# A change to a kernel

A Trainium2 kernel in raw Bass. Each change is traced through the code before it is run; then its result is given, and at the end why.

## The inputs

From the reference program:

~~~python
kernel_name = 'mk_vit_tower_d4_tok_img1024_r4_005dec'
~~~

The reference program's inputs, by name, type and shape:

~~~text
x: float32 [4, 512, 256, 4]
L0_tok_weight: float32 [256, 4]
L0_tok_weighted_sum: float32 [256, 256]
L0_attn_Wq: float32 [256, 256]
L0_attn_bq: float32 [256]
L0_attn_Wk: float32 [256, 256]
L0_attn_bk: float32 [256]
L0_attn_Wv: float32 [256, 256]
L0_attn_bv: float32 [256]
L0_attn_Wo: float32 [256, 256]
L0_attn_bo: float32 [256]
L0_attn_Wks: float32 [256]
L0_attn_bks: float32 []
L0_ffn_w_gate: float32 [768, 256]
L0_ffn_w_up: float32 [768, 256]
L0_ffn_w_down: float32 [256, 768]
L1_attn_wq: float32 [256, 256]
L1_attn_bq: float32 [256]
L1_attn_wk: float32 [256, 256]
L1_attn_bk: float32 [256]
L1_attn_wv: float32 [256, 256]
L1_attn_bv: float32 [256]
L1_attn_wo: float32 [256, 256]
L1_attn_bo: float32 [256]
L1_attn_gamma: float32 [256]
L1_attn_beta: float32 [256]
L1_attn_pe: float32 [1, 1250, 256]
L1_ffn_sim_matrix: float32 [256, 16]
L1_ffn_gates: float32 [16]
L1_ffn_q_proj: float32 [16, 256, 64]
L1_ffn_k_proj: float32 [16, 256, 64]
L1_ffn_v_proj: float32 [16, 256, 64]
L1_ffn_o_proj: float32 [16, 64, 256]
L2_attn_W_spin: float32 [256, 256]
L2_attn_b_spin: float32 [256]
L2_attn_W_global: float32 [256, 256]
L2_attn_W_J: float32 [256, 256]
L2_attn_beta: float32 [1]
L2_ffn_w_gate: float32 [704, 256]
L2_ffn_w_up: float32 [704, 256]
L2_ffn_w_down: float32 [256, 704]
L3_attn_qkv_w: float32 [256, 768]
L3_attn_qkv_b: float32 [768]
L3_attn_out_w: float32 [256, 256]
L3_attn_out_b: float32 [256]
L3_attn_g_attn: float32 [256]
L3_attn_b_attn: float32 [256]
L3_attn_g1: float32 [256]
L3_attn_b1: float32 [256]
L3_attn_g2: float32 [256]
L3_attn_b2: float32 [256]
L3_attn_w_ctx: float32 [256, 256]
L3_attn_w_x: float32 [256, 256]
L3_attn_b_inl: float32 [256]
L3_attn_ff_w1: float32 [256, 1024]
L3_attn_ff_b1: float32 [1024]
L3_attn_ff_w2: float32 [1024, 256]
L3_attn_ff_b2: float32 [256]
L3_ffn_attn_mask: bool [1024, 1024]
L3_ffn_Wg: float32 [256, 16]
L3_ffn_Wq: float32 [16, 256, 64]
L3_ffn_bq: float32 [16, 64]
L3_ffn_Wkv: float32 [16, 256, 128]
L3_ffn_bkv: float32 [16, 128]
L3_ffn_Wo: float32 [16, 64, 256]
L3_ffn_bo: float32 [256]
L3_ffn_ln_g: float32 [256]
L3_ffn_ln_b: float32 [256]
~~~

## The kernel

This version passes the check below. Parts that the changes do not touch are left out, as marked.

~~~python
from contextlib import ExitStack, contextmanager
import numpy as np
import concourse.bass as bass
import concourse.mybir as mybir
# ... lines 5 to 10 stand in the diff
ds = bass.ds
P = 128
B, T, C = 4, 512, 256
N = B * T
NT = N // P
CT = C // P
TPB = T // P
H, D = 16, 16
GH = 4
NG = H // GH
PARTS = 6
LN_EPS = 1e-5
NEG = -1e30
MAGIC = 12582912.0
class Core:
# ... lines 26 to 29 left out
    def load(self, eng, dst, name, sem, pattern=None, **sizes):
# ... lines 31 to 33 left out
        eng.dma_start(dst, src).then_inc(sem, 16)
# ... lines 35 to 41 left out
def stage(k, name, sems, buffers=(), psum=()):
# ... lines 43 to 45 left out
    with ExitStack() as ctx:
        bufs = {b: ctx.enter_context(nc.sbuf_tensor(f"{name}_{b}", [P, cols], dt)) for b, cols, dt in buffers}
        s = Stage(**mine, **bufs)
        s.ps = ctx.enter_context(nc.psum_tensor(f"{name}_ps", [P, 8, 512], F32))
        s.block = ctx.enter_context(nc.Block())
# ... lines 51 to 54 left out
def clear_retired(k, pool):
    for x in k.to_clear:
        pool.sem_clear(x)
class Chain:
    def __init__(self, eng, sem, per_pass=0):
        self.eng, self.sem, self.per_pass, self.n, self.base, self.offset = eng, sem, per_pass, 0, 0, 0
    def loop(self, per_pass):
        self.offset, self.per_pass = self.n, per_pass
    def start(self, i):
        self.base, self.n = i * self.per_pass + self.offset, 0
    def end(self):
        assert self.n == self.per_pass, (self.n, self.per_pass)
# ... lines 67 to 71 left out
    def link(self, ins):
        self.mark(ins)
        self.settle()
def copy_rows(ap, n):
    return ap.rearrange("p (a b) -> p a b", b=n)
class ConstantMaker:
# ... lines 78 to 83 left out
        ch = Chain(pool, s["c_pool"])
# ... lines 85 to 116 left out
    def vector(self, dve):
        nc, c, s = self.k.nc, self.c, self.s
        ch = Chain(dve, s["c_dve"])
        dve.wait_ge(s["c_made"], 1)
        nc.vector.tensor_copy(c.identb[:, :], c.ident[:, :]).then_inc(s["c_col"], 1)
# ... lines 122 to 162 left out
        def _(pool):
            clear_retired(k, pool)
            pool.wait_ge(s["w"], 32)
            nc.gpsimd.partition_broadcast(s["wd"][:, :], s["wd"][0:1, :], P).then_inc(s["wb"], 1)
            pool.wait_ge(s["wb"], 1)
            maker.gpsimd(pool)
# ... lines 169 to 207 left out
def attention(k, c, name, h, src, pre, w, out_mode, mask, x=None, ctx_out=None):
    nc = k.nc
    with ExitStack() as ctx:
        def sb(n, cols, dt=F32):
            return ctx.enter_context(nc.sbuf_tensor(f"{name}_{n}", [P, cols], dt))
# ... lines 213 to 223 left out
def attention_project(k, c, name, src, pre, w, scratch, v, ksr, x):
# ... lines 225 to 231 left out
    with stage(k, name, sems, bufs) as s:
        xn = [s["xnb"][:, i * G4:(i + 1) * G4] for i in range(2)]
        xf = [s["xfb"][:, i * CT * T:(i + 1) * CT * T] for i in range(2)]
        part = [[t_[:, i * 4 * T:(i + 1) * 4 * T] for t_ in (s["hib"], s["midb"], s["lob"])] for i in range(2)]
        V_BANKS = (4, 5, 7)
        @s.block.gpsimd
        def _(pool):
            clear_retired(k, pool)
            if x is not None and pre == "pe":
                for b in range(B):
                    pool.wait_ge(s["xn"], b + 1)
                    nc.gpsimd.tensor_copy(x[:, b * G4:(b + 1) * G4], xn[b % 2]).then_inc(s["pool"], 1)
# ... lines 244 to 300 left out
        def _(act):
# ... lines 302 to 304 left out
            for b in range(B):
# ... lines 306 to 311 left out
                for m in range(4):
# ... lines 313 to 315 left out
                    nc.scalar.activation(s["qfb"][:, m * T:(m + 1) * T], s.ps[:, 2 + m % 2, :], ACT.Identity,
                                         bias=w.bqk[:, m:m + 1], scale=0.25 if m < 2 else 1.0).then_inc(s["qf"], 1)
# ... lines 318 to 375 left out
        def _(pool):
            clear_retired(k, pool)
# ... lines 378 to 434 left out
        def _(act):
            for b in range(B):
                for kt in range(TPB):
                    n = b * TPB + kt
                    act.wait_ge(s["mt"], n + 1)
                    nc.scalar.copy(maskt[:, n * T + kt * P:(n + 1) * T], bank(b, kt)[:, kt * P:]).then_inc(s["md"], 1)
def attention_core(k, c, name, scratch, v, att, mask, maskb, maskt):
# ... lines 442 to 450 left out
    with stage(k, name, sems, bufs) as s:
        G = GH * T
# ... lines 453 to 464 left out
        def run(eng, body, ch=None):
# ... lines 466 to 505 left out
        def _(pe):
# ... lines 507 to 590 left out
            end = Step(B - 1, NG - 1)
# ... lines 592 to 594 left out
        def _(dve):
# ... lines 596 to 610 left out
            def normalise(x):
# ... lines 612 to 615 left out
                dst = att[:, ds(x.b * (TPB * C), TPB * C)].rearrange("p (t g j d) -> p t g j d", t=TPB, g=NG, j=GH)
# ... lines 617 to 645 left out
        def _(act):
# ... lines 647 to 651 left out
            def rows_out(x):
                act.wait_ge(s["mt"], x.n + 1)
                wait(act, s["rp"], x.n - 1)
                nc.scalar.copy(mrow[x.par][96:P, :], s.ps[96:P, 6, :]).then_inc(s["mc"], 1)
            def sums_out(x):
                act.wait_ge(s["ov"], 4 * x.n + 4)
                act.wait_ge(s["ot"], x.n + 1)
                nc.scalar.copy(s["osb"][:, :], s.ps[:, 7, :]).then_inc(s["of"], 1)
# ... lines 660 to 699 left out
def attention_output(k, c, name, w, att, h, out_mode, x, ctx_out):
    nc = k.nc
    with stage(k, name, ["tr", "af", "y", "yb", "yd"], [("afb", 4 * C, F32), ("yb_", 2 * C, F32)]) as s:
# ... lines 703 to 705 left out
        def _(pool):
            clear_retired(k, pool)
            for t in range(NT):
                cols = slice(t * C, (t + 1) * C)
                y = ctx_out[:, cols] if out_mode == "ctx" else s["yb_"][:, t % 2 * C:(t % 2 + 1) * C]
                pool.wait_ge(s["yb"], t + 1)
                nc.gpsimd.tensor_tensor(res[:, cols], res[:, cols], y, ALU.add).then_inc(s["yd"], 1)
        @s.block.tensor
        def _(pe):
# ... lines 715 to 722 left out
            for t in range(NT):
# ... lines 724 to 728 left out
                mm.then_inc(s["tr"], 1)
# ... lines 730 to 733 left out
        def _(act):
            for t in range(NT):
                act.wait_ge(s["tr"], t + 1)
                if t >= 4:
                    act.wait_ge(s["y"], t - 3)
                nc.scalar.copy(af[t % 4], s.ps[:, t % 4, 0:C]).then_inc(s["af"], 1)
        @s.block.vector
        def _(dve):
            for t in range(NT):
                y = ctx_out[:, t * C:(t + 1) * C] if out_mode == "ctx" else s["yb_"][:, t % 2 * C:(t % 2 + 1) * C]
                dve.wait_ge(s["y"], t + 1)
                if t >= 2 and out_mode != "ctx":
                    dve.wait_ge(s["yd"], t - 1)
                nc.vector.tensor_tensor(y, s.ps[:, 4 + t % 4, 0:C], w.bo[:, :], ALU.add).then_inc(s["yb"], 1)
def norm_tiles(k, dve, ch, s, src, dst, b, n):
# ... lines 749 to 751 left out
        last = nc.vector.bn_stats(s["stt"][:, j * 6:j * 6 + 6], src[:, ds(b * G4 + j * C, C)])
    ch.link(last)
    for j in range(TPB):
        last = nc.vector.bn_aggr(s["mv"][:, 2 * j:2 * j + 2], s["stt"][:, j * 6:j * 6 + 6])
    last.then_inc(s["var"], 1)
    dve.wait_ge(s["sd"], n + 1)
    ch.link(nc.vector.reciprocal(s["rsv"][:, :], s["sdv"][:, :]))
    for j in range(TPB):
        last = nc.vector.tensor_scalar(dst[:, ds(b * G4 + j * C, C)], src[:, ds(b * G4 + j * C, C)],
                                       s["mv"][:, 2 * j:2 * j + 1], s["rsv"][:, j:j + 1], ALU.subtract, ALU.mult)
    ch.link(last)
def norm_sd(k, c, act, s, n):
# ... lines 764 to 775 stand in the diff
    ch.mark(nc.vector.tensor_scalar(p2.bitcast(U32), a.bitcast(U32), 0x7F800000, None, ALU.bitwise_and))
    yield
    ch.settle()
    ch.mark(nc.vector.tensor_scalar(p2, p2, 1.0, None, ALU.max))
    yield
    ch.settle()
    ch.mark(nc.vector.scalar_tensor_tensor(t, p2, STEP_MAGIC, a, ALU.mult, ALU.add))
    yield
    ch.settle()
    ch.mark(nc.vector.scalar_tensor_tensor(out, p2, -STEP_MAGIC, t, ALU.mult, ALU.add))
    yield
    ch.settle()
FF = 768
FT = FF // P
def quantised_buffers(k, ctx, name):
    w = Weights()
    w.gate, w.up, w.down = (ctx.enter_context(k.nc.sbuf_tensor(f"{name}_{n}", [P, FT * C], F32))
                            for n in ("gate", "up", "down"))
    return w
class WeightQuantiser:
    SEMS = ["q_ld", "q_dve", "q_q", "q_tr", "q_cp"]
    W = FT * C
    @staticmethod
    def buffers(kind):
        W = WeightQuantiser.W
# ... lines 801 to 806 left out
        W, s = self.W, self.s
# ... lines 808 to 810 left out
    def vector(self, dve, matrices=(0, 1, 2)):
        nc, s, kind, W = self.k.nc, self.s, self.kind, self.W
        blk = 32 if kind == "int4" else 16
        NB = W // blk
        ch = self.chain = self.chain or Chain(dve, s["q_dve"])
        dve.wait_ge(s["q_ld"], 48)
        for i in matrices:
# ... lines 818 to 821 left out
            sc, inv = s["q_sc"][:, :], s["q_inv"][:, :]
# ... lines 823 to 835 left out
            nc.vector.tensor_tensor(mb, mb, spread(sc), ALU.mult).then_inc(s["q_q"], 1)
            dve.wait_ge(s["q_q"], i + 1)
    def tensor(self, pe):
        nc, s, W = self.k.nc, self.s, self.W
        for i in range(3):
# ... lines 841 to 843 left out
            for g in range(3):
# ... lines 845 to 847 left out
                for u in range(4):
                    a, b_ = (4 * g + u) % across, (4 * g + u) // across
                    last = nc.tensor.transpose(s.ps[:, self.bank + n % 4, u * P:(u + 1) * P],
                                               s["q_nat"][:, i * W + a * cols + b_ * P:i * W + a * cols + (b_ + 1) * P],
                                               self.c.ident[:, :])
                last.then_inc(s["q_tr"], 1)
    def scalar(self, act):
        nc, s, w = self.k.nc, self.s, self.w
        for n in range(9):
            act.wait_ge(s["q_tr"], n + 1)
            dst = (w.gate, w.up, w.down)[n // 3]
            nc.scalar.copy(dst[:, (n % 3) * T:(n % 3 + 1) * T], s.ps[:, self.bank + n % 4, :]).then_inc(s["q_cp"], 1)
QMAX = 32767.0
def quantised_ffn(k, c, h, w):
    nc = k.nc
# ... lines 863 to 869 stand in the diff
        def scale(ch, m, unit, s_, r_):
            if unit is not None:
                ch.link(nc.vector.tensor_scalar(col["t"], col[m], unit, 1.0 / QMAX, ALU.mult, ALU.mult))
            else:
                ch.link(nc.vector.tensor_scalar(col["t"], col[m], 1.0 / QMAX, None, ALU.mult))
            ch.link(nc.vector.tensor_scalar(col[s_], col["t"], 1e-12, None, ALU.max))
            ch.link(nc.vector.reciprocal(col[r_], col[s_]))
            if unit is not None:
                ch.link(nc.vector.tensor_scalar(col[r_], col[r_], unit, None, ALU.mult))
# ... lines 879 to 1055 stand in the diff
                @s.block.vector
                def _(dve):
                    ch = Chain(dve, s["dve"])
# ... lines 1059 to 1071 stand in the diff
                            nc.vector.scalar_tensor_tensor(h[:, t * C:(t + 1) * C], s.ps[:, t % 4, 0:C], col["so"],
                                                           h[:, t * C:(t + 1) * C], ALU.mult, ALU.add).then_inc(s["yd"], 1)
                @s.block.scalar
                def _(act):
# ... lines 1076 to 1084 stand in the diff
                        pe.wait_ge(s["o"], b + 1)
                        for j in range(TPB):
                            t = b * TPB + j
                            if t >= 4:
                                pe.wait_ge(s["yd"], t - 3)
                            for i in range(FT):
                                mm = nc.tensor.matmul(s.ps[:, t % 4, 0:C],
                                                      ob[b % 2][:, i * T + j * P:i * T + (j + 1) * P],
                                                      w.down[:, i * C:(i + 1) * C], start=i == 0, stop=i == FT - 1)
                            mm.then_inc(s["y"], 1)
G4 = TPB * C
def fetch(k, sp, sem, items):
    for buf, inp, pattern, sizes in items:
# ... lines 1098 to 1103 left out
def all_stats(k, dve, ch, s, src):
    nc = k.nc
    for t in range(NT):
        last = nc.vector.bn_stats(s["stt"][:, t * 6:(t + 1) * 6], src[:, t * C:(t + 1) * C])
    ch.link(last)
    for t in range(NT):
        last = nc.vector.bn_aggr(s["mv"][:, 2 * t:2 * t + 2], s["stt"][:, t * 6:t * 6 + 6])
    last.then_inc(s["var"], 1)
    dve.wait_ge(s["var"], 1)
    dve.wait_ge(s["sd"], 1)
    ch.link(nc.vector.reciprocal(s["rsv"][:, :], s["sdv"][:, :]))
def all_sd(k, c, act, s):
    act.wait_ge(s["var"], 1)
    k.nc.scalar.activation(s["sdv"][:, :], s["mv"][:, :].rearrange("p (t s) -> p t s", s=2)[:, :, 1], ACT.Sqrt,
                           bias=c.eps[:, 0:1]).then_inc(s["sd"], 1)
# ... lines 1119 to 1121 left out
        last = nc.vector.tensor_scalar(dst[:, t * C:(t + 1) * C], src[:, t * C:(t + 1) * C],
                                       s["mv"][:, 2 * t:2 * t + 1], s["rsv"][:, t:t + 1], ALU.subtract, ALU.mult)
# ... lines 1124 to 1130 left out
def norm_all(k, c, name, src, dst, gamma=None, beta=None, add_to=None, items=(), rows=()):
    nc = k.nc
    with stage(k, name, ["dve", "var", "sd", "gd", "bd", "done", "ld", "b"],
# ... lines 1134 to 1136 left out
            def _(sp):
                fetch(k, sp, s["ld"], items)
                sp.wait_ge(s["ld"], 16 * len(items))
# ... lines 1140 to 1153 left out
        def _(dve):
            ch = Chain(dve, s["dve"])
            def add(b):
                dve.wait_ge(s["bd"], b + 1)
                a = add_to[:, b * G4:(b + 1) * G4]
                nc.vector.tensor_tensor(a, a, dst[:, b * G4:(b + 1) * G4], ALU.add).then_inc(s["done"], 1)
# ... lines 1160 to 1172 left out
        def _(act):
            for b in range(B):
                norm_sd(k, c, act, s, b)
def pe_turn(k, c, ps, src, sem, width=C):
# ... lines 1177 to 1183 left out
def act_turn(k, act, ps, dst, wait, n, done):
    for a in range(2):
        act.wait_ge(wait, 2 * n + a + 1)
        k.nc.scalar.copy(copy_rows(dst, T)[:, :, a * 256:(a + 1) * 256], copy_rows(ps[:, a, :], 256)).then_inc(done, 1)
KP_ = ("(a p) n -> p a n", {"p": P})
def mixture(k, c, h):
    nc = k.nc
    E, HD = 16, 64
    with ExitStack() as ctx:
        def sb(n, cols, dt=F32):
            return ctx.enter_context(nc.sbuf_tensor(f"m_{n}", [P, cols], dt))
# ... lines 1195 to 1201 left out
        with stage(k, "m_w", ["sq", "nps", "sd", "dve", "sg", "low"], [("sqb", CT * E, F32), ("rn", E, F32)]) as s:
# ... lines 1203 to 1212 left out
            def _(dve):
                ch = Chain(dve, s["dve"])
                nc.vector.tensor_tensor(s["sqb"][:, :], sim[:, :], sim[:, :], ALU.mult).then_inc(s["sq"], 1)
# ... lines 1216 to 1221 left out
            def _(pe):
                pe.wait_ge(s["sq"], 1)
                for i in range(CT):
                    mm = nc.tensor.matmul(s.ps[:, 0, 0:E], c.ones[:, :], s["sqb"][:, i * E:(i + 1) * E], start=i == 0,
                                          stop=i == CT - 1)
                mm.then_inc(s["nps"], 1)
            @s.block.scalar
            def _(act):
                nc.scalar.activation(gates[:, :], gates[:, :], ACT.Sigmoid).then_inc(s["sg"], 1)
                act.wait_ge(s["nps"], 1)
                nc.scalar.activation(s["rn"][:, :], s.ps[:, 0, 0:E], ACT.Sqrt).then_inc(s["sd"], 1)
        route_and_project(k, c, x, rw, qkv, wq, sim, gates, lower, E, HD)
        mixture_attention(k, c, h, rw, qkv, wo, E, HD)
def route_and_project(k, c, x, rw, qkv, wq, sim, gates, lower, E, HD):
    nc = k.nc
    EH = E * HD
    with stage(k, "m_r", ["xs", "tr", "xf", "sq", "sd", "lg", "dve", "ex", "rwr", "pj", "pd", "pj0", "gtr"],
# ... lines 1239 to 1243 left out
        def _(pool):
            clear_retired(k, pool)
            with pool.Fori(0, B) as b:
                pool.wait_ge(s["pj0"], b + 1)
                nc.gpsimd.tensor_copy(s["xsb"][:, :], x[:, ds(b * G4, G4)]).then_inc(s["xs"], 1)
# ... lines 1249 to 1257 left out
                        mm = nc.tensor.matmul(s.ps[:, 0, j * E:(j + 1) * E], s["xfb"][:, i * T + j * P:i * T + (j + 1) * P],
                                              sim[:, i * E:(i + 1) * E], start=i == 0, stop=i == CT - 1)
# ... lines 1260 to 1286 left out
        def _(dve):
# ... lines 1288 to 1290 left out
            with dve.Fori(0, B) as b:
# ... lines 1292 to 1294 left out
                l3, g3, p3, e3 = (copy_rows(v[:, :], E) for v in (s["lgb"], s["gt"], s["pos"], s["ebuf"]))
                big, big2 = (v[:, :].rearrange("p (j e f) -> p j e f", e=E, f=E) for v in (s["big"], s["big2"]))
# ... lines 1297 to 1337 left out
def mixture_attention(k, c, h, rw, qkv, wo, E, HD):
    nc = k.nc
    EH = E * HD
    with stage(k, "m_a", ["qs", "tr", "qf", "sc", "mx", "ex", "pt", "pc", "o", "od", "dve", "mt", "mf", "y", "yd"],
# ... lines 1342 to 1348 left out
        def _(pool):
            clear_retired(k, pool)
            with pool.Fori(0, B) as b:
                pool.wait_ge(s["tr"], b + 1)
                nc.gpsimd.tensor_copy(copy_rows(s["qsb"][:, :], 2 * HD),
                                      qkv[:, ds(b * TPB * 3 * HD, TPB * 3 * HD)].rearrange("p (t n) -> p t n", n=3 * HD)
                                      [:, :, 0:2 * HD]).then_inc(s["qs"], 1)
        @s.block.tensor
        def _(pe):
            pe.sem_inc(s["tr"], 1)
            pe.sem_inc(s["yd"], 1)
# ... lines 1360 to 1411 left out
        def _(act):
            with act.Fori(0, B) as b:
# ... lines 1414 to 1416 left out
                def exponentials(j):
                    act.wait_ge(s["mx"], b * TPB + j + 1)
                    nc.scalar.activation(p[j % 2][:, 0:(j + 1) * P], s.ps[:, 1 + j % 2, 0:(j + 1) * P], ACT.Exp,
                                         bias=nm[j % 2], accum_out=den[j % 2]).then_inc(s["ex"], 1)
# ... lines 1421 to 1465 left out
def spin_attention(k, c, h, w2):
    nc = k.nc
    with ExitStack() as ctx:
        def sb(n, cols, dt=F32):
            return ctx.enter_context(nc.sbuf_tensor(f"p_{n}", [P, cols], dt))
# ... lines 1471 to 1476 left out
        S, E = sb("S", CT * N), sb("E", CT * N)
        st = sb("st", NT * C)
        W = CT * T
        with stage(k, "p_s", ["dve", "var", "sd", "xn", "tr", "xf", "sf", "sfd", "ef", "efd", "st", "std", "mfi", "gi",
# ... lines 1481 to 1488 left out
            def _(pool):
                clear_retired(k, pool)
                spread_rows(k, pool, s["ld"], items, rows, s["b"])
            @s.block.sync
            def _(sp):
                fetch(k, sp, s["ld"], items)
                quantiser.load(sp)
            @s.block.tensor
            def _(pe):
                def turn(b):
                    pe.wait_ge(s["xn"], b + 1)
                    if b:
                        pe.wait_ge(s["xf"], 2 * b)
                    pe_turn(k, c, s.ps, x[:, b * G4:(b + 1) * G4], s["tr"])
# ... lines 1503 to 1543 left out
            def _(act):
# ... lines 1545 to 1549 left out
                for b in range(B):
                    if b + 1 < B:
                        act_turn(k, act, s.ps, xf[(b + 1) % 2], s["tr"], b + 1, s["xf"])
                    for m in range(CT):
# ... lines 1554 to 1556 left out
                        nc.scalar.activation(S[:, b * W + m * T:b * W + (m + 1) * T], s.ps[:, 2 + m, :], ACT.Identity,
                                             bias=bc[:, m:m + 1], accum_out=s["sum"][:, b % 2 * CT + m:b % 2 * CT + m + 1]
# ... lines 1559 to 1611 left out
            def _(pool):
                clear_retired(k, pool)
                pool.sem_inc(s["sc"], NB)
                with pool.Fori(0, B // 2) as i:
                    for u in range(2):
                        pool.wait_ge(s["sc"], i * NB + NB)
                        nc.gpsimd.tensor_copy(es[u], E[:, ds(i * (2 * W) + u * W, W)]).then_inc(s["es"], 1)
# ... lines 1619 to 1684 left out
                        nc.vector.tensor_tensor(a, a, tho[j % 2], ALU.add).then_inc(s["yd"], 1)
# ... lines 1686 to 1700 left out
def fp4_ffn(k, c, h, w):
    nc = k.nc
    NP = NT // 2
    I = 704
    HI = I // 2
    XB, HB_ = 2 * C // 16, 2 * I // 16
    with ExitStack() as ctx:
        def sb(n, cols, dt=F32):
            return ctx.enter_context(nc.sbuf_tensor(f"f2_{n}", [P, cols], dt))
# ... lines 1710 to 1719 left out
            def _(pool):
                clear_retired(k, pool)
# ... lines 1722 to 1780 left out
                    nc.vector.tensor_tensor(d, d, s.ps[:, 7, :], ALU.add).then_inc(s["yd"], 1)
# ... lines 1782 to 1883 left out
def inertial_attention(k, c, h):
    nc = k.nc
    H4 = 1024
    HT = H4 // P
    with ExitStack() as ctx:
        def sb(n, cols, dt=F32):
            return ctx.enter_context(nc.sbuf_tensor(f"i_{n}", [P, cols], dt))
# ... lines 1891 to 1896 left out
        bi, b1, b2, g1, be1, g2, be2 = (sb("bi", CT), sb("b1", HT), sb("b2", C), sb("g1", C), sb("be1", C),
                                        sb("g2", C), sb("be2", C))
# ... lines 1899 to 1906 left out
            xf, cf, z = (inner.enter_context(nc.sbuf_tensor(f"i_{n}", [P, CT * N], F32)) for n in ("xf", "cf", "z"))
# ... lines 1908 to 1911 left out
                def _(sp):
                    fetch(k, sp, s["ld"], items)
# ... lines 1914 to 1970 left out
                    pe.sem_inc(s["mm"], 1)
# ... lines 1972 to 1999 left out
                def _(act):
                    with act.Fori(0, STEPS) as i:
                        for b in range(B):
                            act.wait_ge(s["arg"], 4 * i + b + 1)
                            nc.scalar.activation(slot(s["arg0"], b), slot(s["arg0"], b), ACT.Tanh).then_inc(s["u"], 1)
# ... lines 2005 to 2014 left out
                def _(pool):
                    clear_retired(k, pool)
# ... lines 2017 to 2028 left out
                def _(dve):
                    for n in range(NT // 2):
                        dve.wait_ge(s["tr"], n + 1)
                        d = x[:, n * 2 * C:(n + 1) * 2 * C]
                        nc.vector.tensor_tensor(d, d, s.ps[:, n % 4, :], ALU.add).then_inc(s["x"], 1)
# ... lines 2034 to 2039 left out
        xf = [s["xfb"][:, i * CT * T:(i + 1) * CT * T] for i in range(2)]
# ... lines 2041 to 2063 left out
            def turn(b):
                pe.wait_ge(s["bd"], b + 1)
                if b:
                    pe.wait_ge(s["xf"], 2 * b)
                pe_turn(k, c, s.ps, xs[:, b * G4:(b + 1) * G4], s["tr"])
# ... lines 2069 to 2111 left out
                    nc.vector.tensor_tensor(d, d, s.ps[:, 6 + n % 2, 0:C], ALU.add).then_inc(s["yd"], 1)
# ... lines 2113 to 2138 left out
                ch.link(nc.vector.tensor_tensor(s["rsv"][:, :], s["rsv"][:, :], s["rs2"][:, :], ALU.mult))
# ... lines 2140 to 2157 left out
            def _(act):
                act.wait_ge(s["var"], 1)
                nc.scalar.activation(s["sdv"][:, :], mv[:, :, 1], ACT.Sqrt, bias=c.eps[:, 0:1]).then_inc(s["sd"], 1)
                act.wait_ge(s["var"], 2)
                nc.scalar.activation(s["sdv"][:, :], s["v2"][:, :], ACT.Sqrt, bias=c.eps[:, 0:1]).then_inc(s["sd"], 1)
# ... lines 2163 to 2180 left out
def attention_weights(k, ctx, name, sparse=False, pre=None):
    nc = k.nc
    w = Weights()
    def sb(n, cols):
        return ctx.enter_context(nc.sbuf_tensor(f"{name}_{n}", [P, cols], F32))
# ... lines 2186 to 2225 left out
        def _(dve):
            dve.wait_ge(w.loaded, w.loads)
            nc.vector.tensor_scalar(w.bqk[:, 0:2], w.bqk[:, 0:2], 0.25, None, ALU.mult).then_inc(s["q"], 1)
            if sparse:
                for i in range(CT):
                    nc.vector.tensor_copy(w.wks[:, i * P:(i + 1) * P],
                                          w.wksc[:, i:i + 1].to_broadcast([P, P])).then_inc(s["b"], 1)
    return w
def build(nc, dram, out):
    k = Core(nc, dram)
    with ExitStack() as top:
        def sb(n, cols, dt=F32):
            return top.enter_context(nc.sbuf_tensor(n, [P, cols], dt))
        c = Constants()
        c.ident, c.ones, c.eps = sb("ident", P), sb("ones", P), sb("eps", 1)
        c.magic, c.minus_magic = sb("magic", 1), sb("minus_magic", 1)
        c.identb, c.fold, c.tri, c.onesb, c.lnm, c.lnlo, c.causal = (
            sb(n, P, BF16) for n in ("identb", "fold", "tri", "onesb", "lnm", "lnlo", "causal"))
        c.before, c.future = (sb(n, TPB * T, BF16) for n in ("before", "future"))
# ... lines 2245 to 2321 left out
~~~

## The check

Each version is built for the chip and then run in the instruction-level simulator with its race detector on. The run must end, and the outputs must be finite and agree with the reference within bounds. A version can fail by a data race, a semaphore race, a deadlock, NaN or inf, wrong values, a read of memory that it has not written, or a refusal by the build. The simulator fills memory that was never written with NaN and refuses most reads of bytes that still belong to an earlier tile.

## Change 1, to the kernel above

~~~diff
--- before.py
+++ after.py
@@ -5,6 +5,8 @@
 F32 = mybir.dt.float32
 BF16 = mybir.dt.bfloat16
 U32 = mybir.dt.uint32
+I16 = mybir.dt.int16
+U16 = mybir.dt.uint16
 ALU = mybir.AluOpType
 ACT = mybir.ActivationFunctionType
 AX = mybir.AxisListType
@@ -764,12 +766,6 @@
     act.wait_ge(s["var"], n + 1)
     k.nc.scalar.activation(s["sdv"][:, :], s["mv"][:, :].rearrange("p (t s) -> p t s", s=2)[:, :, 1], ACT.Sqrt,
                            bias=c.eps[:, 0:1]).then_inc(s["sd"], 1)
-def all_reduce_stage(k, s, out):
-    @s.block.gpsimd
-    def _(pool):
-        clear_retired(k, pool)
-        pool.wait_ge(s["m"], 1)
-        k.nc.gpsimd.partition_all_reduce(out, s["m1"][:, :], P, bass.bass_isa.ReduceOp.max).then_inc(s["all"], 1)
 STEP_MAGIC = 6291456.0
 TIES_DOWN = 0.99999988
 def fp4_round(nc, ch, out, a, p2, t):
@@ -863,7 +859,6 @@
     with ExitStack() as ctx:
         def sb(n, cols, dt=F32):
             return ctx.enter_context(nc.sbuf_tensor(f"f0_{n}", [P, cols], dt))
-        x = sb("x", NT * C)
         sc = sb("sc", 16)
         col = {n: sc[:, i:i + 1] for i, n in enumerate(
             ("maxx", "maxg", "maxu", "maxs", "maxo", "sx", "rx", "sg", "rg", "su", "ru", "ss", "rs", "so", "ro", "t"))}
@@ -879,177 +874,203 @@
         def integers(ch, out, v, r, top=QMAX):
             ch.link(nc.vector.tensor_scalar(out, v, r, MAGIC, ALU.mult, ALU.add))
             return nc.vector.tensor_scalar(out, out, MAGIC, top, ALU.subtract, ALU.min)
-        with stage(k, "f0n", ["dve", "var", "sd", "m", "all"],
-                   [("stt", TPB * 6, F32), ("mv", TPB * 2, F32), ("sdv", TPB, F32), ("rsv", TPB, F32),
-                    ("mx", B, F32), ("m1", 1, F32)]) as s:
-            @s.block.gpsimd
-            def _(pool):
-                clear_retired(k, pool)
-                pool.wait_ge(s["m"], 1)
-                nc.gpsimd.partition_all_reduce(col["maxx"], s["m1"][:, :], P, bass.bass_isa.ReduceOp.max).then_inc(s["all"], 1)
-            @s.block.vector
-            def _(dve):
-                ch = Chain(dve, s["dve"])
-                for b in range(B):
-                    norm_tiles(k, dve, ch, s, h, x, b, b)
-                    ch.link(nc.vector.tensor_reduce(s["mx"][:, ds(b, 1)], x[:, ds(b * TPB * C, TPB * C)], AX.X, ALU.max,
-                                                    apply_absolute_value=True))
-                nc.vector.tensor_reduce(s["m1"][:, :], s["mx"][:, :], AX.X, ALU.max).then_inc(s["m"], 1)
-            @s.block.scalar
-            def _(act):
-                for b in range(B):
-                    norm_sd(k, c, act, s, b)
         with ExitStack() as big:
             G = big.enter_context(nc.sbuf_tensor("f0_G", [P, FT * N], F32))
             U = big.enter_context(nc.sbuf_tensor("f0_U", [P, FT * N], F32))
+            Us = big.enter_context(nc.sbuf_tensor("f0_Us", [P, FT * N], BF16))
             GB = TPB * C
-            with stage(k, "f0u", ["dve", "xi", "tr", "xf", "gu", "ev", "seen", "m", "all"],
-                       [("xi0", 2 * GB, F32), ("xfb", 2 * CT * T, F32), ("mx", B * 2 * FT, F32), ("m1", 2, F32)]) as s:
-                xi = [s["xi0"][:, i * GB:(i + 1) * GB] for i in range(2)]
-                xf = [s["xfb"][:, i * CT * T:(i + 1) * CT * T] for i in range(2)]
+            with nc.sbuf_tensor("f0_x", [P, NT * C], F32) as x:
+                with stage(k, "f0n", ["dve", "var", "sd", "m", "all"],
+                           [("stt", TPB * 6, F32), ("mv", TPB * 2, F32), ("sdv", TPB, F32), ("rsv", TPB, F32),
+                            ("mx", B, F32), ("m1", 1, F32)]) as s:
+                    @s.block.gpsimd
+                    def _(pool):
+                        clear_retired(k, pool)
+                        pool.wait_ge(s["m"], 1)
+                        nc.gpsimd.partition_all_reduce(col["maxx"], s["m1"][:, :], P, bass.bass_isa.ReduceOp.max).then_inc(s["all"], 1)
+                    @s.block.vector
+                    def _(dve):
+                        ch = Chain(dve, s["dve"])
+                        for b in range(B):
+                            norm_tiles(k, dve, ch, s, h, x, b, b)
+                            ch.link(nc.vector.tensor_reduce(s["mx"][:, ds(b, 1)], x[:, ds(b * TPB * C, TPB * C)], AX.X, ALU.max,
+                                                            apply_absolute_value=True))
+                        nc.vector.tensor_reduce(s["m1"][:, :], s["mx"][:, :], AX.X, ALU.max).then_inc(s["m"], 1)
+                    @s.block.scalar
+                    def _(act):
+                        for b in range(B):
+                            norm_sd(k, c, act, s, b)
+                with stage(k, "f0u", ["dve", "xi", "tr", "xf", "gu", "ev", "seen", "m", "all"],
+                           [("xi0", 2 * GB, F32), ("xfb", 2 * CT * T, F32), ("mx", B * 2 * FT, F32), ("m1", 2, F32)]) as s:
+                    xi = [s["xi0"][:, i * GB:(i + 1) * GB] for i in range(2)]
+                    xf = [s["xfb"][:, i * CT * T:(i + 1) * CT * T] for i in range(2)]
+                    @s.block.gpsimd
+                    def _(pool):
+                        clear_retired(k, pool)
+                        pool.wait_ge(s["m"], 2)
+                        for i, m in enumerate(("maxg", "maxu")):
+                            nc.gpsimd.partition_all_reduce(col[m], s["m1"][:, i:i + 1], P,
+                                                           bass.bass_isa.ReduceOp.max).then_inc(s["all"], 1)
+                    @s.block.vector
+                    def _(dve):
+                        ch = Chain(dve, s["dve"])
+                        scale(ch, "maxx", None, "sx", "rx")
+                        def front(b):
+                            if b >= 2:
+                                dve.wait_ge(s["tr"], 2 * b - 2)
+                            integers(ch, xi[b % 2], x[:, b * GB:(b + 1) * GB], col["rx"]).then_inc(s["xi"], 1)
+                        front(0)
+                        for b in range(B):
+                            if b + 1 < B:
+                                front(b + 1)
+                            for m in range(2 * FT):
+                                n = 2 * FT * b + m
+                                dve.wait_ge(s["ev"], n + 1)
+                                q = (m % 2) * B * FT + b * FT + m // 2
+                                a = (m // 2) * N + b * T
+                                nc.vector.tensor_reduce(s["mx"][:, q:q + 1], (G, U)[m % 2][:, a:a + T], AX.X, ALU.max,
+                                                        apply_absolute_value=True).then_inc(s["seen"], 1)
+                        dve.wait_ge(s["seen"], B * 2 * FT)
+                        for i in range(2):
+                            nc.vector.tensor_reduce(s["m1"][:, i:i + 1], s["mx"][:, i * B * FT:(i + 1) * B * FT], AX.X,
+                                                    ALU.max).then_inc(s["m"], 1)
+                    @s.block.scalar
+                    def _(act):
+                        for b in range(B):
+                            for a in range(2):
+                                act.wait_ge(s["tr"], 2 * b + a + 1)
+                                nc.scalar.copy(copy_rows(xf[b % 2], T)[:, :, a * 256:(a + 1) * 256],
+                                               copy_rows(s.ps[:, a, :], 256)).then_inc(s["xf"], 1)
+                            for m in range(2 * FT):
+                                n = 2 * FT * b + m
+                                act.wait_ge(s["gu"], n + 1)
+                                at = slice((m // 2) * N + b * T, (m // 2) * N + (b + 1) * T)
+                                if m % 2 == 0:
+                                    nc.scalar.copy(G[:, at], s.ps[:, 2 + n % 6, :]).then_inc(s["ev"], 1)
+                                else:
+                                    nc.scalar.activation(Us[:, at], s.ps[:, 2 + n % 6, :], ACT.Sign)
+                                    nc.scalar.activation(U[:, at], s.ps[:, 2 + n % 6, :], ACT.Abs).then_inc(s["ev"], 1)
+                    @s.block.tensor
+                    def _(pe):
+                        def turn(b):
+                            pe.wait_ge(s["xi"], b + 1)
+                            if b:
+                                pe.wait_ge(s["xf"], 2 * b)
+                            for a in range(2):
+                                for i in range(CT):
+                                    for jj in range(2):
+                                        j = 2 * a + jj
+                                        last = nc.tensor.transpose(s.ps[:, a, i * 256 + jj * P:i * 256 + (jj + 1) * P],
+                                                                   xi[b % 2][:, j * C + i * P:j * C + (i + 1) * P],
+                                                                   c.ident[:, :])
+                                last.then_inc(s["tr"], 1)
+                        turn(0)
+                        for b in range(B):
+                            if b + 1 < B:
+                                turn(b + 1)
+                            pe.wait_ge(s["xf"], 2 * b + 2)
+                            for m in range(2 * FT):
+                                n = 2 * FT * b + m
+                                if n >= 6:
+                                    pe.wait_ge(s["ev"], n - 5)
+                                wt = (w.gate, w.up)[m % 2]
+                                for i in range(CT):
+                                    mm = nc.tensor.matmul(s.ps[:, 2 + n % 6, :],
+                                                          wt[:, i * FF + (m // 2) * P:i * FF + (m // 2 + 1) * P],
+                                                          xf[b % 2][:, i * T:(i + 1) * T], start=i == 0, stop=i == CT - 1)
+                                mm.then_inc(s["gu"], 1)
+            W = 1024
+            NW = FT * N // W
+            Gi = big.enter_context(nc.sbuf_tensor("f0_Gi", [P, FT * N], I16))
+            with stage(k, "f0q", ["dve", "sc", "gi", "ga", "sig", "sq", "g2", "ua", "ua_act", "g3", "o", "m", "all"],
+                       [("sigb", 2 * W, F32), ("sqb", 2 * W, U16), ("gab", 2 * W, I16), ("mx", NW, F32),
+                        ("mo", NW, F32), ("m1", 2, F32)]) as s:
+                def part(v, n):
+                    return v[:, n * W:(n + 1) * W]
+                gate_by_act, up_by_act = (5, 9), (3, 5, 7, 9)
                 @s.block.gpsimd
                 def _(pool):
                     clear_retired(k, pool)
-                    pool.wait_ge(s["m"], 2)
-                    for i, m in enumerate(("maxg", "maxu")):
-                        nc.gpsimd.partition_all_reduce(col[m], s["m1"][:, i:i + 1], P,
-                                                       bass.bass_isa.ReduceOp.max).then_inc(s["all"], 1)
-                @s.block.vector
-                def _(dve):
-                    ch = Chain(dve, s["dve"])
-                    scale(ch, "maxx", None, "sx", "rx")
-                    def front(b):
-                        if b >= 2:
-                            dve.wait_ge(s["tr"], 2 * b - 2)
-                        integers(ch, xi[b % 2], x[:, b * GB:(b + 1) * GB], col["rx"]).then_inc(s["xi"], 1)
-                    front(0)
-                    for b in range(B):
-                        if b + 1 < B:
-                            front(b + 1)
-                        for m in range(2 * FT):
-                            n = 2 * FT * b + m
-                            dve.wait_ge(s["ev"], n + 1)
-                            q = (m % 2) * B * FT + b * FT + m // 2
-                            a = (m // 2) * N + b * T
-                            nc.vector.tensor_reduce(s["mx"][:, q:q + 1], (G, U)[m % 2][:, a:a + T], AX.X, ALU.max,
-                                                    apply_absolute_value=True).then_inc(s["seen"], 1)
-                    dve.wait_ge(s["seen"], B * 2 * FT)
-                    for i in range(2):
-                        nc.vector.tensor_reduce(s["m1"][:, i:i + 1], s["mx"][:, i * B * FT:(i + 1) * B * FT], AX.X,
-                                                ALU.max).then_inc(s["m"], 1)
-                @s.block.scalar
-                def _(act):
-                    for b in range(B):
-                        for a in range(2):
-                            act.wait_ge(s["tr"], 2 * b + a + 1)
-                            nc.scalar.copy(copy_rows(xf[b % 2], T)[:, :, a * 256:(a + 1) * 256],
-                                           copy_rows(s.ps[:, a, :], 256)).then_inc(s["xf"], 1)
-                        for m in range(2 * FT):
-                            n = 2 * FT * b + m
-                            act.wait_ge(s["gu"], n + 1)
-                            dst = (G, U)[m % 2]
-                            nc.scalar.copy(dst[:, (m // 2) * N + b * T:(m // 2) * N + (b + 1) * T],
-                                           s.ps[:, 2 + n % 6, :]).then_inc(s["ev"], 1)
-                @s.block.tensor
-                def _(pe):
-                    def turn(b):
-                        pe.wait_ge(s["xi"], b + 1)
-                        if b:
-                            pe.wait_ge(s["xf"], 2 * b)
-                        for a in range(2):
-                            for i in range(CT):
-                                for jj in range(2):
-                                    j = 2 * a + jj
-                                    last = nc.tensor.transpose(s.ps[:, a, i * 256 + jj * P:i * 256 + (jj + 1) * P],
-                                                               xi[b % 2][:, j * C + i * P:j * C + (i + 1) * P],
-                                                               c.ident[:, :])
-                            last.then_inc(s["tr"], 1)
-                    turn(0)
-                    for b in range(B):
-                        if b + 1 < B:
-                            turn(b + 1)
-                        pe.wait_ge(s["xf"], 2 * b + 2)
-                        for m in range(2 * FT):
-                            n = 2 * FT * b + m
-                            if n >= 6:
-                                pe.wait_ge(s["ev"], n - 5)
-                            wt = (w.gate, w.up)[m % 2]
-                            for i in range(CT):
-                                mm = nc.tensor.matmul(s.ps[:, 2 + n % 6, :],
-                                                      wt[:, i * FF + (m // 2) * P:i * FF + (m // 2 + 1) * P],
-                                                      xf[b % 2][:, i * T:(i + 1) * T], start=i == 0, stop=i == CT - 1)
-                            mm.then_inc(s["gu"], 1)
-            W = 1024
-            NW = FT * N // W
-            with stage(k, "f0s", ["dve", "sc", "r", "g", "sig", "m", "all"],
-                       [("sig0", 4 * W, F32), ("mx", NW, F32), ("m1", 1, F32)]) as s:
-                all_reduce_stage(k, s, col["maxs"])
+                    for i, m in enumerate(("maxs", "maxo")):
+                        pool.wait_ge(s["m"], i + 1)
+                        nc.gpsimd.partition_all_reduce(col[m], s["m1"][:, i:i + 1], P, bass.bass_isa.ReduceOp.max
+                                                       ).then_inc(s["all"], 1)
                 @s.block.vector
                 def _(dve):
                     ch = Chain(dve, s["dve"])
                     scale(ch, "maxg", col["sx"], "sg", "rg")
                     scale(ch, "maxu", col["sx"], "su", "ru")
                     dve.sem_inc(s["sc"], 1)
-                    ch.loop(16)
-                    with dve.Fori(0, NW // 4) as n2:
-                        ch.start(n2)
-                        for u in range(4):
-                            g = G[:, ds(n2 * 4 * W + u * W, W)]
-                            dve.wait_ge(s["r"], 4 * n2 + u + 1)
-                            nc.vector.tensor_scalar(g, g, MAGIC, None, ALU.subtract).then_inc(s["g"], 1)
-                        for u in range(4):
-                            g, sg = G[:, ds(n2 * 4 * W + u * W, W)], s["sig0"][:, u * W:(u + 1) * W]
-                            dve.wait_ge(s["sig"], 4 * n2 + u + 1)
-                            ch.link(integers(ch, sg, sg, 65536.0, 65535.0))
-                            ch.link(nc.vector.tensor_tensor(g, g, sg, ALU.mult))
-                            ch.link(nc.vector.tensor_reduce(s["mx"][:, ds(n2 * 4 + u, 1)], g, AX.X, ALU.max,
-                                                            apply_absolute_value=True))
-                        ch.end()
-                    nc.vector.tensor_reduce(s["m1"][:, :], s["mx"][:, :], AX.X, ALU.max).then_inc(s["m"], 1)
+                    def gate_integers(n):
+                        if n < NW and n not in gate_by_act:
+                            nc.vector.tensor_scalar(part(Gi, n), part(G, n), col["rg"], None, ALU.mult
+                                                    ).then_inc(s["gi"], 1)
+                    for n in range(3):
+                        gate_integers(n)
+                    for n in range(NW):
+                        sq, ga = part(s["sqb"], n % 2), part(s["gab"], n % 2)
+                        gate_integers(n + 3)
+                        dve.wait_ge(s["sig"], n + 1)
+                        if n >= 2:
+                            dve.wait_ge(s["g2"], n - 1)
+                        nc.vector.tensor_scalar(sq, part(s["sigb"], n % 2), 65536.0, 65535.0, ALU.mult, ALU.min
+                                                ).then_inc(s["sq"], 1)
+                        dve.wait_ge(s["ga"], n + 1)
+                        dve.wait_ge(s["gi"], min(n + 4, NW))
+                        dve.wait_ge(s["sq"], n + 1)
+                        nc.vector.tensor_tensor_reduce(part(G, n), ga, sq, 1.0, 0.0, ALU.mult, ALU.max,
+                                                       s["mx"][:, n:n + 1]).then_inc(s["g2"], 1)
+                    dve.wait_ge(s["g2"], NW)
+                    nc.vector.tensor_reduce(s["m1"][:, 0:1], s["mx"][:, :], AX.X, ALU.max).then_inc(s["m"], 1)
+                    dve.wait_ge(s["all"], 1)
+                    ch.link(nc.vector.tensor_scalar(col["sg"], col["sg"], 1.0 / 65536.0, None, ALU.mult))
+                    scale(ch, "maxs", col["sg"], "ss", "rs")
+                    dve.sem_inc(s["sc"], 1)
+                    for n in range(NW):
+                        ua, g3 = part(s["gab"], n % 2), part(s["sqb"], n % 2)
+                        if n >= 2:
+                            dve.wait_ge(s["o"], n - 1)
+                        if n in up_by_act:
+                            dve.wait_ge(s["ua_act"], up_by_act.index(n) + 1)
+                        else:
+                            nc.vector.tensor_scalar(ua, part(U, n), col["ru"], None, ALU.mult).then_inc(s["ua"], 1)
+                            dve.wait_ge(s["ua"], n + 1 - len([m for m in up_by_act if m < n]))
+                        dve.wait_ge(s["g3"], n + 1)
+                        nc.vector.tensor_tensor_reduce(part(G, n), g3, ua, 1.0, 0.0, ALU.mult, ALU.max,
+                                                       s["mo"][:, n:n + 1]).then_inc(s["o"], 1)
+                    dve.wait_ge(s["o"], NW)
+                    nc.vector.tensor_reduce(s["m1"][:, 1:2], s["mo"][:, :], AX.X, ALU.max).then_inc(s["m"], 1)
                 @s.block.scalar
                 def _(act):
                     act.wait_ge(s["sc"], 1)
-                    with act.Fori(0, NW // 4) as n2:
-                        for u in range(4):
-                            g = G[:, ds(n2 * 4 * W + u * W, W)]
-                            nc.scalar.activation(g, g, ACT.Identity, bias=c.magic[:, 0:1], scale=col["rg"]
-                                                 ).then_inc(s["r"], 1)
-                        for u in range(4):
-                            up = U[:, ds(n2 * 4 * W + u * W, W)]
-                            nc.scalar.activation(up, up, ACT.Identity, bias=c.magic[:, 0:1], scale=col["ru"])
-                        for u in range(4):
-                            act.wait_ge(s["g"], 4 * n2 + u + 1)
-                            act.sem_inc(s["sc"], 1)
-                            nc.scalar.activation(s["sig0"][:, u * W:(u + 1) * W], G[:, ds(n2 * 4 * W + u * W, W)],
-                                                 ACT.Sigmoid, scale=col["sg"]).then_inc(s["sig"], 1)
-            with stage(k, "f0m", ["dve", "sc", "r", "m", "all"], [("mx", NW, F32), ("m1", 1, F32)]) as s:
-                all_reduce_stage(k, s, col["maxo"])
-                @s.block.vector
-                def _(dve):
-                    ch = Chain(dve, s["dve"])
-                    ch.link(nc.vector.tensor_scalar(col["sg"], col["sg"], 1.0 / 65536.0, None, ALU.mult))
-                    scale(ch, "maxs", col["sg"], "ss", "rs")
-                    dve.sem_inc(s["sc"], 1)
-                    ch.loop(2)
-                    with dve.Fori(0, NW) as n:
-                        ch.start(n)
-                        g = G[:, ds(n * W, W)]
-                        dve.wait_ge(s["r"], n + 1)
-                        ch.link(nc.vector.scalar_tensor_tensor(g, g, MAGIC, U[:, ds(n * W, W)], ALU.subtract, ALU.mult))
-                        ch.link(nc.vector.tensor_reduce(s["mx"][:, ds(n, 1)], g, AX.X, ALU.max,
-                                                        apply_absolute_value=True))
-                        ch.end()
-                    nc.vector.tensor_reduce(s["m1"][:, :], s["mx"][:, :], AX.X, ALU.max).then_inc(s["m"], 1)
-                @s.block.scalar
-                def _(act):
-                    act.wait_ge(s["sc"], 1)
-                    with act.Fori(0, NW) as n:
-                        g, up = G[:, ds(n * W, W)], U[:, ds(n * W, W)]
-                        nc.scalar.activation(up, up, ACT.Identity, bias=c.minus_magic[:, 0:1])
-                        nc.scalar.activation(g, g, ACT.Identity, bias=c.magic[:, 0:1], scale=col["rs"]
-                                             ).then_inc(s["r"], 1)
-            with stage(k, "f0d", ["dve", "sc", "r", "o", "y", "yd"], [("ob", 2 * FT * T, F32)]) as s:
-                ob = [s["ob"][:, i * FT * T:(i + 1) * FT * T] for i in range(2)]
+                    for n in range(NW):
+                        if n + 3 in gate_by_act:
+                            nc.scalar.activation(part(Gi, n + 3), part(G, n + 3), ACT.Identity, scale=col["rg"]
+                                                 ).then_inc(s["gi"], 1)
+                        act.wait_ge(s["gi"], min(n + 4, NW))
+                        if n >= 2:
+                            act.wait_ge(s["sq"], n - 1)
+                        nc.scalar.activation(part(s["sigb"], n % 2), part(Gi, n), ACT.Sigmoid, scale=col["sg"]
+                                             ).then_inc(s["sig"], 1)
+                        if n >= 2:
+                            act.wait_ge(s["g2"], n - 1)
+                        nc.scalar.activation(part(s["gab"], n % 2), part(G, n), ACT.Abs, scale=col["rg"]
+                                             ).then_inc(s["ga"], 1)
+                    act.wait_ge(s["sc"], 2)
+                    for n in range(NW):
+                        if n >= 2:
+                            act.wait_ge(s["o"], n - 1)
+                        nc.scalar.activation(part(s["sqb"], n % 2), part(G, n), ACT.Identity, scale=col["rs"]
+                                             ).then_inc(s["g3"], 1)
+                        if n + 1 in up_by_act:
+                            act.wait_ge(s["o"], n)
+                            nc.scalar.activation(part(s["gab"], (n + 1) % 2), part(U, n + 1), ACT.Identity, scale=col["ru"]
+                                                 ).then_inc(s["ua_act"], 1)
+            with stage(k, "f0d", ["dve", "sc", "r", "x", "sgn", "o", "y", "yd"], [("oib", 2 * FT * T, I16)]) as s:
+                oi = [copy_rows(s["oib"][:, i * FT * T:(i + 1) * FT * T], T) for i in range(2)]
+                ob = [U[:, i * FT * T:(i + 1) * FT * T] for i in range(2)]
+                def batch(v, b):
+                    return copy_rows(v[:, :], N)[:, :, b * T:(b + 1) * T]
                 @s.block.gpsimd
                 def _(pool):
                     clear_retired(k, pool)
@@ -1059,13 +1080,27 @@
                     ch.link(nc.vector.tensor_tensor(col["ss"], col["ss"], col["su"], ALU.mult))
                     scale(ch, "maxo", col["ss"], "so", "ro")
                     dve.sem_inc(s["sc"], 1)
+                    def signs(b):
+                        bits = batch(Gi, b).bitcast(U16)
+                        nc.vector.tensor_tensor(bits, bits, batch(Us, b).bitcast(U16), ALU.bitwise_xor).then_inc(s["x"], 1)
+                        dve.wait_ge(s["x"], b + 1)
+                        nc.vector.tensor_scalar(bits, bits, 0x8000, 0x3F80, ALU.bitwise_and, ALU.bitwise_or
+                                                ).then_inc(s["sgn"], 1)
                     def front(b):
                         dve.wait_ge(s["r"], b + 1)
-                        nc.vector.tensor_scalar(ob[b % 2], ob[b % 2], MAGIC, None, ALU.subtract).then_inc(s["o"], 1)
+                        dve.wait_ge(s["sgn"], b + 1)
+                        if b >= 2:
+                            dve.wait_ge(s["y"], TPB * (b - 1))
+                        nc.vector.tensor_tensor(copy_rows(ob[b % 2], T), oi[b % 2], batch(Gi, b).bitcast(BF16), ALU.mult
+                                                ).then_inc(s["o"], 1)
+                    signs(0)
                     front(0)
+                    signs(1)
                     for b in range(B):
                         if b + 1 < B:
                             front(b + 1)
+                        if b + 2 < B:
+                            signs(b + 2)
                         for j in range(TPB):
                             t = b * TPB + j
                             dve.wait_ge(s["y"], t + 1)
@@ -1076,9 +1111,8 @@
                     act.wait_ge(s["sc"], 1)
                     for b in range(B):
                         if b >= 2:
-                            act.wait_ge(s["y"], TPB * (b - 1))
-                        nc.scalar.activation(copy_rows(ob[b % 2], T), copy_rows(G[:, :], N)[:, :, b * T:(b + 1) * T],
-                                             ACT.Identity, bias=c.magic[:, 0:1], scale=col["ro"]).then_inc(s["r"], 1)
+                            act.wait_ge(s["o"], b - 1)
+                        nc.scalar.activation(oi[b % 2], batch(G, b), ACT.Identity, scale=col["ro"]).then_inc(s["r"], 1)
                 @s.block.tensor
                 def _(pe):
                     for b in range(B):
~~~

### Trace

1. The hunks, in order.
 - Hunk 1 adds the dtypes `I16` and `U16`.
 - Hunk 2 deletes `all_reduce_stage`.
 - Hunk 3 drops the outer `x`.
 - Hunk 4a puts `f0n` and `f0u` under `with nc.sbuf_tensor("f0_x", ...)`, adds `Us` (bf16), and evicts up tiles as `Sign` into `Us` and `Abs` into `U`.
 - Hunk 4b replaces `f0s` and `f0m` by one stage `f0q`: `Gi` (int16), `sigb`, `sqb`, `gab`, `mx`, `mo`, `m1`, and thirteen semaphores. `gi` is incremented by two engines.
 - Hunk 4c and the last hunks give `f0d` `oib` (int16), with `ob` now inside `U`, plus semaphores `x` and `sgn`, and a changed ScalarE wait.

2. Deleted helper. Its printed callers, `f0s` and `f0m`, go with it. Each new stage still has a gpsimd body with `clear_retired`. Whether an omitted line calls the helper is not visible. The outer `x` is read only in `f0n` and `f0u`, both inside the new scope.

3. Space, in bytes per partition, in `f0q`.
 - G is 12288*4 = 49152, U 49152, Us 24576, Gi 24576: 147456 in all.
 - The stage adds sigb 8192, sqb 4096, gab 4096, mx 48, mo 48, m1 8: 16488. The sum is 163944.
 - `h` is 16384, the three weights 18432, `sc` 64.
 - Constants are ident and ones 1024, eps and the magics 12, seven bf16 tiles 1792, before and future 8192: 11020.
 - The total is 209844. The Trainium skill's SBUF page gives about 208 KiB usable, so about 3,000 remain.
 
 `x` is released before `Gi` enters. In `f0u`, 122880+16384+16584+45900 = 201748 is smaller. Omitted top-level tiles could consume the margin; the printed lines fit.

4. `f0u` eviction. For odd m, `Sign` carries no increment and `Abs` follows with `.then_inc(s["ev"], 1)`. Can PE overwrite bank 2 + n%6 while `Sign` still reads? PE waits `ev >= n-5` before reuse six tiles later. Both reads are on ScalarE, whose queue the Trainium skill's PSUM page calls strict FIFO, and `Abs` is the later one. At n=7, PE waits for ev 2, the `Abs` of n=1. That closes it. `Us` is first read two stages later. VectorE's reduction reads `U` after `ev`.

5. `gi`, the semaphore with two incrementing engines. NW = 12288/1024 = 12. VectorE makes parts 0,1,2 first, then part n+3 in trip n except 5 and 9. ScalarE makes 5 in trip 2 and 9 in trip 6. Can ScalarE's increment satisfy a wait meant for a VectorE part?
 - Trip 0: ScalarE waits for 4, parts 0-3, all VectorE.
 - Trip 1: it waits for 5, parts 0-4.
 - Trip 2: only after that wait does it issue part 5, so 6 means 0-5. VectorE skips 5 and waits for `sig` 3 and `gi` 6 before trip 3 issues part 6.
 - Trip 5: wait for 9, parts 0-8. Trip 6: ScalarE's part 9 makes 10, and VectorE waits for 10 before part 10.
 - Trips 7 and 8 give 11 and 12. Trips 9-11 keep `min(n+4, NW)` = 12.
 
 Every change of incrementing engine is separated by a wait for the full earlier count. No wait has two possible meanings.

6. First `f0q` loop, buffers and progress.
 - `sq` at n writes sqb[n%2] after `g2 >= n-1`, so the reader of n-2 is finished.
 - ScalarE rewrites sigb[n%2] after `sq >= n-1` and gab[n%2] after `g2 >= n-1`.
 - `tensor_tensor_reduce` overwrites part(G, n) after `ga >= n+1` and the `gi` wait, which cover both readers of that part.
 - Deadlock? At n=2, ScalarE's sigmoid needs `gi` 6, whose last count is its own part 5, and `sq` 1. VectorE supplied parts 0-4 by trip 1. Abs 2 needs `g2` 1 from trip 0. At n=11, ScalarE needs `sq` 10 and `g2` 10, both from VectorE trip 9. The chain advances.

7. Between loops. VectorE waits for `g2 >= 12`, reduces `mx` to m1 column 0, and waits for `all` 1 before rescaling `col["sg"]`. Could ScalarE still read `sg` in a sigmoid? VectorE has already waited for `sig` 12. `sc` reaches 2 only after the linked `rs`, and ScalarE waits for 2.

8. Second loop.
 - ScalarE's g3 at n waits for `o >= n-1` before sqb[n%2]. At n=0,1 the first loop's readers are covered by `sc` 2.
 - For n+1=3, ScalarE waits for `o >= 2`, so the product of part 1, last reader of gab[1], is done. VectorE trip 3 waits for `ua_act` 1.
 - Counts of `ua`: n=4 needs 4 (0,1,2,4). n=10 needs 11-4 = 7 (0,1,2,4,6,8,10). n=11 needs 8. All match.
 - Cycle? ScalarE at n=2 emits g3 3 before waiting for `o` 2, which needs only trips 0 and 1. At n=8 it waits for `o` 8 after g3 9. No cycle. VectorE's n=11 write of gab[1] follows `o >= 10`, past part 9.

9. Values. G becomes |gate| times the sigmoid integer, nonnegative, so a max seeded with 0.0 equals the old absolute max. The old clamp `min 65535` still holds before conversion to uint16. The int16 values reach 32767 at most, apart from fp32 rounding far below one half. Is int conversion round-to-nearest, as MAGIC was? The Trainium skill does not say. `ga` and `Gi` use the same product, so they agree in magnitude under any symmetric rounding. Products are formed in fp32 as before.

10. Signs in `f0d`. `Gi` has its sign in bit 15, and so has bf16 `Us`. XOR, `& 0x8000`, `| 0x3F80` gives bf16 ±1.0. A zero in either factor leaves magnitude zero, so its sign is harmless. The skill's raw-bit section says a uint16 stream is zero-extended and the bitwise ops are exact. The second op waits for `x >= b+1`. All operands are SBUF and of equal [128, 6, 512] shape.

11. `f0d` order. `signs(0)`, `front(0)`, `signs(1)`; trip 0 does `front(1)` and `signs(2)`, and trip 1 `front(2)`. `front(2)` needs sgn 3 (given), r 3 and y 4. ScalarE at b=2 waits for `o >= 1`, the read of oi[0]. y 4 means batch 0's matmuls have read ob[0]. `front(3)` needs y 8, and trip 1 has already taken yd for those tiles. No stall. `ob` covers U[:, 0:6144], whose last readers were in `f0q`, an earlier Block. PE reads it after `o >= b+1`.

12. Instruction legality. `tensor_tensor_reduce` takes int16 and uint16 in SBUF with fp32 output, and the engine computes in fp32. Its argument order is not documented in any visible line; nothing printed contradicts the call. Gpsimd touches SBUF only. Semaphore names in each stage are distinct from buffer names.

13. Weighing. No fault was found on any printed line. The riskiest new access is ScalarE's write of gab for up parts beside VectorE's own writes, closed by `act.wait_ge(s["o"], n)`. The two-engine `gi` is closed by the alternating waits of step 5. What remains is the 3 KiB space margin, the conversion rounding and the new instruction's form. The forecast is a pass.

Verdict before the run: it passes the check (chance of passing: 77 in 100).

### Result

The version passed the check. It also gave the right result on a Trainium2 chip.

## Why change 1 passed

A near version failed with a data race:

~~~text
RaceCondition: Single-core race (core 0)
WRITE(f0q_gab) without proper synchronization with prior op WRITE(f0q_gab) which is DVE instruction #611, but this WRITE is only synchronized with DVE instructions through #610.
Prior Instruction I-4853 : DVE TensorScalarPtr out=[dt.int16@f0q_gab_set+1024:[[2048, 128], [1, 1024]]] in=[dt.float32@f0_U_set+1024:[[12288, 128], [1, 1024]], dt.float32@f0_sc_set+10:[[16, 128], [1, 1]]] op0=AluOpType.mult reverse0=False op1=AluOpType.bypass reverse1=False apply_transpose=False is_tensor_scalar_addr=False is_scalar_tensor_tensor=False is_tensor_tensor_scan=False negate_second_output=False  update:S[f0q_ua]++1
[cut]
~~~

From that version to this one:

~~~diff
--- before.py
+++ after.py
@@ -983,5 +983,5 @@
             NW = FT * N // W
             Gi = big.enter_context(nc.sbuf_tensor("f0_Gi", [P, FT * N], I16))
-            with stage(k, "f0q", ["dve", "sc", "gi", "ga", "sig", "sq", "g2", "ua", "g3", "o", "m", "all"],
+            with stage(k, "f0q", ["dve", "sc", "gi", "ga", "sig", "sq", "g2", "ua", "ua_act", "g3", "o", "m", "all"],
                        [("sigb", 2 * W, F32), ("sqb", 2 * W, U16), ("gab", 2 * W, I16), ("mx", NW, F32),
                         ("mo", NW, F32), ("m1", 2, F32)]) as s:
@@ -1031,7 +1031,9 @@
                         if n >= 2:
                             dve.wait_ge(s["o"], n - 1)
-                        if n not in up_by_act:
+                        if n in up_by_act:
+                            dve.wait_ge(s["ua_act"], up_by_act.index(n) + 1)
+                        else:
                             nc.vector.tensor_scalar(ua, part(U, n), col["ru"], None, ALU.mult).then_inc(s["ua"], 1)
-                        dve.wait_ge(s["ua"], n + 1)
+                            dve.wait_ge(s["ua"], n + 1 - len([m for m in up_by_act if m < n]))
                         dve.wait_ge(s["g3"], n + 1)
                         nc.vector.tensor_tensor_reduce(part(G, n), g3, ua, 1.0, 0.0, ALU.mult, ALU.max,
@@ -1062,7 +1064,7 @@
                                              ).then_inc(s["g3"], 1)
                         if n + 1 in up_by_act:
-                            act.wait_ge(s["o"], n - 1)
+                            act.wait_ge(s["o"], n)
                             nc.scalar.activation(part(s["gab"], (n + 1) % 2), part(U, n + 1), ACT.Identity, scale=col["ru"]
-                                                 ).then_inc(s["ua"], 1)
+                                                 ).then_inc(s["ua_act"], 1)
             with stage(k, "f0d", ["dve", "sc", "r", "x", "sgn", "o", "y", "yd"], [("oib", 2 * FT * T, I16)]) as s:
                 oi = [copy_rows(s["oib"][:, i * FT * T:(i + 1) * FT * T], T) for i in range(2)]
~~~

The likeliest place to break is `gab`, which VectorE and ScalarE both write in the second `f0q` loop. VectorE puts part 1 in slot 1 with `nc.vector.tensor_scalar(ua, ...)`. At ScalarE's trip n=2, part 3 goes to slot (2+1)%2 = 1.

The version's `act.wait_ge(s["o"], n)` demands `o` 2. That count comes from the products of parts 0 and 1, and the second product itself waited for `ua` 2 on part 1's write. So both the write and the last read of slot 1 are finished before ScalarE writes.

The near version had `act.wait_ge(s["o"], n - 1)`: at n=2 that is `o` 1, the product of part 0 only. The message agrees: the prior write, VectorE #611 (I-4853), has output `f0q_gab_set+1024` and input `f0_U_set+1024`, which is part 1 into slot 1. The later write's address is cut from the text. Synchronization reaches only #610, which the code places right before part 1's write: the product of part 0, `o` 1. The only ScalarE write of `gab` that waits for `o` 1 is part 3. The diff also gives ScalarE's parts their own semaphore, `ua_act`, so that VectorE's `ua` counts have one meaning; the message printed here does not report that second weakness.

The deciding rule comes from the code and the message: a slot's new writer on another engine must be ordered after the slot's own last user, not only after the one before it. The near version on a chip: not run.

The trace in hindsight. The forecast was right. Step 8 decided it: it names `o >= 2` for part 3 and "last reader of gab[1]", the very wait whose weaker form raced, and step 13 ranks it first.

Recounted: the `ua` counts 4, 7 and 8, the thirteen semaphores, and 209844 bytes with about 3,000 to spare all hold.

Steps 9 and 12 left doubts: integer rounding and the argument order of `tensor_tensor_reduce`. The pass and the right result on the chip settle both for this kernel. Step 3's total rested on left-out top-level tiles; the build's acceptance settles that it fits. Step 2 also rested on left-out lines for callers of the removed helper, settled the same way.

To carry over. When two engines take turns writing a two-slot buffer, compute for each cross-engine wait which part last used that slot, and check that the awaited count includes that part's own consumer.
